# A change to a kernel

A Trainium2 kernel in raw Bass. Each change is traced through the code before it is run; then its result is given, and at the end why.

## The inputs

From the reference program:

~~~python
kernel_name = 'mk_conv_seq_d4_conv_nhwc256_r2_e030a0'
~~~

The reference program's inputs, by name, type and shape:

~~~text
x: float32 [4, 64, 128, 128]
L0_conv_w1: float32 [16, 64]
L0_conv_bn1_gamma: float32 [16]
L0_conv_bn1_beta: float32 [16]
L0_conv_bn1_mean: float32 [16]
L0_conv_bn1_var: float32 [16]
L0_conv_x_min: float32 [16, 4]
L0_conv_x_max: float32 [16, 4]
L0_conv_y_min: float32 [16, 4]
L0_conv_y_max: float32 [16, 4]
L0_conv_bn2_gamma: float32 [64]
L0_conv_bn2_beta: float32 [64]
L0_conv_bn2_mean: float32 [64]
L0_conv_bn2_var: float32 [64]
L1_conv_ln1_w: float32 [4, 64]
L1_conv_ln1_b: float32 [4, 64]
L1_conv_ln2_w: float32 [4, 64]
L1_conv_ln2_b: float32 [4, 64]
L1_conv_w1: float32 [4, 2, 64, 64]
L1_conv_w2: float32 [4, 2, 64, 64]
L1_conv_b1: float32 [4, 2, 64]
L1_conv_b2: float32 [4, 2, 64]
L1_conv_mlp_w1: float32 [4, 64, 256]
L1_conv_mlp_b1: float32 [4, 256]
L1_conv_mlp_w2: float32 [4, 256, 64]
L1_conv_mlp_b2: float32 [4, 64]
L2_conv_w1: float32 [16, 64]
L2_conv_bn1_gamma: float32 [16]
L2_conv_bn1_beta: float32 [16]
L2_conv_bn1_mean: float32 [16]
L2_conv_bn1_var: float32 [16]
L2_conv_x_min: float32 [16, 4]
L2_conv_x_max: float32 [16, 4]
L2_conv_y_min: float32 [16, 4]
L2_conv_y_max: float32 [16, 4]
L2_conv_bn2_gamma: float32 [64]
L2_conv_bn2_beta: float32 [64]
L2_conv_bn2_mean: float32 [64]
L2_conv_bn2_var: float32 [64]
L3_conv_w1: float32 [16, 64]
L3_conv_bn1_gamma: float32 [16]
L3_conv_bn1_beta: float32 [16]
L3_conv_bn1_mean: float32 [16]
L3_conv_bn1_var: float32 [16]
L3_conv_x_min: float32 [16, 4]
L3_conv_x_max: float32 [16, 4]
L3_conv_y_min: float32 [16, 4]
L3_conv_y_max: float32 [16, 4]
L3_conv_bn2_gamma: float32 [64]
L3_conv_bn2_beta: float32 [64]
L3_conv_bn2_mean: float32 [64]
L3_conv_bn2_var: float32 [64]
~~~

## The kernel

This version passes the check below. Parts that the changes do not touch are left out, as marked.

~~~python
from contextlib import ExitStack
import numpy as np
import concourse.bass as bass
from concourse import mybir
F32 = mybir.dt.float32
F16 = mybir.dt.float16
I32 = mybir.dt.int32
ALU = mybir.AluOpType
ACT = mybir.ActivationFunctionType
AX = mybir.AxisListType
P = 128
B, C = 4, 64
NB = 4
K = C // NB
HALF = P // 2
L = 4
HID = 256
HC = HID // P
KW = P // 2 + 1
THR = 0.01
BANK = 512
UNITS = 4 * B
RING = 8
U_ROWS = HALF // 4
U_CHUNKS = U_ROWS * P // BANK
BN1_EPS, BN2_EPS, LN_EPS = 1e-5, 1e-3, 1e-5
(DELTA_Z, DELTA, IDENT, DFT_W, DFT_H, DFT_HI, IDFT_E, IDFT_O, SYM_E, SYM_O, CENTRE,
 N_CONST) = range(12)
def z_rows():
    return np.arange(P).reshape(2, UNITS // B, U_CHUNKS, -1).transpose(1, 2, 0, 3).reshape(-1)
def row_frequencies():
    return np.arange(P).reshape(HALF, 2).T.reshape(-1)
def constants():
    n = np.arange(P)
    out = np.zeros((N_CONST, P, P))
    out[DELTA] = n[None, :] - n[:, None]
    out[DELTA_Z] = n[None, :] - z_rows()[:, None]
    out[IDENT] = np.eye(P)
    turn = 2 * np.pi * (np.outer(n, n) % P) / P
    out[DFT_H] = np.cos(turn)
    out[DFT_H][HALF + 1:] = -np.sin(turn[HALF + 1:])
# ... lines 42 to 50 stand in the diff
    real[0], real[HALF] = 1 / P, np.cos(turn[HALF]) / P
    imag = -2 * np.sin(turn[1:HALF]) / P
    out[IDFT_E][:KW], out[IDFT_E][KW:] = real, imag
    out[IDFT_O][0], out[IDFT_O][HALF] = real[0], real[HALF]
    out[IDFT_O][1:HALF], out[IDFT_O][KW:] = -imag, real[1:HALF]
    mirror = np.eye(P)[-n % P]
    mirror = mirror[kh][:, kh]
    out[SYM_E], out[SYM_O] = (np.eye(P) + mirror) / 2, (np.eye(P) - mirror) / 2
    for h in range(2):
        out[CENTRE][h * C:(h + 1) * C, h * C:(h + 1) * C] = np.eye(C) - 1 / C
    return out.astype(np.float32)
def chain(eng, sem, count, ins):
    count[0] += 1
    ins.then_inc(sem, 1)
    eng.wait_ge(sem, count[0])
def clear(nc, sems):
    nums = sorted(s.num for s in sems)
    starts = [n for n in nums if n - 1 not in nums]
    for a in starts:
        b = a
        while b in nums:
            b += 1
        nc.gpsimd.sem_clear(range(a, b))
def box_layer(nc, layer, const, w, turns, src, dst, zd, s_par, s_z_out):
    tag = f"box{layer}"
    par_before, z_before = 16 * layer * N_PAR, layer * 16 * UNITS // 4
    with ExitStack() as ctx:
        def sb(name, shape):
            return ctx.enter_context(nc.sbuf_tensor(f"{tag}_{name}", shape, F32))
        def psum(name):
            return ctx.enter_context(nc.psum_tensor(f"{tag}_{name}", [P, BANK], F32))
        def sem(name):
            return ctx.enter_context(nc.semaphore(f"{tag}_{name}"))
        banks = [psum(f"bank{i}") for i in range(8)]
# ... lines 85 to 95 left out
        zs = sb("zs", [P, 4, BANK])
# ... lines 97 to 109 left out
        s_step, s_sqrt, s_var = (sem(x) for x in ("step", "sqrt", "var"))
# ... lines 111 to 129 left out
        def steps(i):
# ... lines 131 to 137 left out
        with nc.Block() as block:
            @block.sync
            def _(sp):
# ... lines 141 to 146 left out
                def load_x(k, u):
                    for b in range(B):
                        sp.dma_start(x[:, u, b], src["pcq"](b)[:, bass.ds(k * NB, NB), :]).then_inc(s_x_ld[u], 16)
# ... lines 150 to 166 left out
                def group(i):
                    for l in range(steps(i)):
# ... lines 169 to 174 left out
                        sp.dma_start(dst(b)[:, bass.ds((i * 3 + u) * NB, NB), :], o[:, l % 4]).then_inc(s_out[l % 4], 16)
# ... lines 176 to 179 left out
            def _(pool):
# ... lines 181 to 193 left out
                def make_raw(i, u):
                    if not is_first_group(i):
                        pool.wait_ge(s_taps, i * 3 + u - 2)
                    for axis in range(2):
                        e = edges[:, axis, :, bass.ds((i * 3 + u) * NB, NB)]
                        d = delta[:, axis, None, None, :].broadcast_to([P, 2, NB, P])
                        ins = nc.gpsimd.tensor_tensor(raw[:, u, 2 * axis:2 * axis + 2], d,
                                                      e[:, :, :, None].broadcast_to([P, 2, NB, P]), ALU.add)
                    ins.then_inc(s_raw, 1)
                def group(i):
# ... lines 204 to 210 left out
                    else:
                        for u in range(steps(i) // B):
# ... lines 213 to 217 left out
            def _(dve):
                n = [0]
                V = nc.vector
                def make_taps(i, u, part):
# ... lines 222 to 226 left out
                    elif part == 1:
# ... lines 228 to 230 left out
                        V.tensor_copy(affine_k[:, u], affine[:, :, bass.ds(k * NB, NB)])
                        V.tensor_tensor(taps[:, u].rearrange("p a n i -> p a (n i)"), r[:, :, 0], r[:, :, 1],
                                        ALU.subtract).then_inc(s_taps, 1)
# ... lines 234 to 237 left out
                V.tensor_reduce(w1_half[:], ident[0:2 * K, 0:2 * K].rearrange("p (h k) -> p h k", h=2), AX.X, ALU.add)
                dve.wait_ge(s_bn1_turn, 1)
                chain(dve, s_step, n, V.tensor_copy(bn1c[:], banks[0][:, 0:4]))
                V.tensor_scalar(inv1c[:], bn1c[:, 0:1], BN1_EPS, None, ALU.add).then_inc(s_var, 1)
# ... lines 242 to 250 left out
                V.tensor_tensor(bias1[:, 1:2], bn1c[:, 3:4], bias1[:, 0:1], ALU.subtract).then_inc(s_bias1, 1)
                dve.wait_ge(s_w1_turn, 1)
                V.tensor_copy(w1bd[:], banks[0][:, 4:4 + 2 * K]).then_inc(s_w1, 1)
                def second_bn():
                    dve.wait_ge(s_par, par_before + 16 * N_PAR)
                    V.tensor_scalar(t2[:, 0, :], bn2[:, 3, :], BN2_EPS, None, ALU.add).then_inc(s_var, 1)
# ... lines 257 to 260 left out
                    V.tensor_tensor(t2[:, 1, :], edges[:, 0, 0, :], edges[:, 0, 1, :], ALU.subtract)
                    chain(dve, s_step, n, V.tensor_tensor(t2[:, 2, :], edges[:, 1, 0, :], edges[:, 1, 1, :],
                                                          ALU.subtract))
                    V.tensor_tensor(bias2, bn2[:, 1, :], bias2, ALU.subtract)
# ... lines 265 to 269 left out
                for t in range(0, UNITS, 2):
# ... lines 271 to 273 left out
                    V.tensor_scalar(zs[:, t % 4, :], banks[z_banks[t % 4]][:], bias1[:, 1:2], None, ALU.add
# ... lines 275 to 285 left out
                def group(i):
                    for l in range(steps(i)):
# ... lines 288 to 293 left out
                        V.tensor_tensor(summed[:, l % 2], pre[:, l % 2], res, ALU.add).then_inc(s_sum, 1)
# ... lines 295 to 299 left out
            def _(act):
# ... lines 301 to 327 left out
                def group(i):
                    for l in range(steps(i)):
# ... lines 330 to 333 left out
                        nc.scalar.activation(half1[:, l % 2], banks[l % 2].rearrange("p (n i) -> p n i", n=NB),
                                             ACT.Copy).then_inc(s_h1, 1)
# ... lines 336 to 342 left out
            def _(pe):
# ... lines 344 to 349 left out
                for t in range(UNITS):
# ... lines 351 to 353 left out
                    for j in range(U_CHUNKS):
                        mm = nc.tensor.matmul(banks[z_banks[t % 4]][j * 2 * K:(j + 1) * 2 * K, :], w1bd[:],
                                              xc[:, t % RING, j * BANK:(j + 1) * BANK], start=True, stop=True)
                    mm.then_inc(s_z_mm, 1)
                def first(i, l):
# ... lines 359 to 370 left out
                def second(i, l):
# ... lines 372 to 386 left out
                def group(i):
                    for l in range(steps(i)):
                        if l + 1 < steps(i) or not is_last_group(i):
                            first(*following(i, l))
                        second(i, l)
                pe.wait_ge(s_par, par_before + 16 * N_PAR)
                first(0, 0)
# ... lines 394 to 398 left out
def box_rows(nc, layer, const, w, src, dst, zd, table, kept, s_early, s_early_par, s_last, s_par, s_z_out):
# ... lines 400 to 402 left out
    with ExitStack() as ctx:
        def sb(name, shape):
            return ctx.enter_context(nc.sbuf_tensor(f"{tag}_{name}", shape, F32))
        def psum(name):
            return ctx.enter_context(nc.psum_tensor(f"{tag}_{name}", [P, BANK], F32))
        def sem(name):
            return ctx.enter_context(nc.semaphore(f"{tag}_{name}"))
        banks = [psum(f"bank{i}") for i in range(8)]
# ... lines 411 to 424 left out
        work = sb("work", [P, 16, BANK])
# ... lines 426 to 430 left out
        s_step, s_sqrt, s_var = (sem(n) for n in ("step", "sqrt", "var"))
        s_image = {t: sem(f"image{t}") for t in range(UNITS // 2, UNITS)}
        s_turn, s_rows_dve, s_rows_act = sem("turn"), sem("rows_dve"), sem("rows_act")
# ... lines 434 to 445 left out
        with nc.Block() as block:
            @block.sync
            def _(sp):
                for t in range(UNITS // 2, UNITS):
# ... lines 450 to 452 left out
                    hs = slice((3 - g) * P // 4, (4 - g) * P // 4)
# ... lines 454 to 456 left out
                def load_taps(k):
                    for a in range(2):
                        first = table[a * C + k * NB:a * C + (k + 1) * NB, :]
                        stretch = bass.AP(first.tensor, first.offset, [[1, P], [2 * P, NB], [1, P]])
# ... lines 461 to 502 left out
            def _(dve):
                n = [0]
                V = nc.vector
                V.tensor_reduce(w1_half[:], ident[0:2 * K, 0:2 * K].rearrange("p (h k) -> p h k", h=2), AX.X, ALU.add)
                dve.wait_ge(s_early_par, 16 * (2 + 4 * P // K))
                V.tensor_scalar(inv1c[:], bn1c[:, 0:1], BN1_EPS, None, ALU.add).then_inc(s_var, 1)
# ... lines 509 to 516 left out
                V.tensor_tensor(bias1[:, 1:2], bn1c[:, 3:4], bias1[:, 0:1], ALU.subtract).then_inc(s_bias1, 1)
                dve.wait_ge(s_w1_turn, 1)
                V.tensor_copy(w1bd[:], banks[0][:, 4:4 + 2 * K]).then_inc(s_w1, 1)
                def make_table():
                    dve.wait_ge(s_par, par_before + 16 * N_PAR)
                    V.tensor_scalar(t2[:, 0, :], bn2[:, 3, :], BN2_EPS, None, ALU.add).then_inc(s_var, 1)
                    dve.wait_ge(s_ends, 16 * 4)
                    for m in range(2):
                        ins = V.tensor_scalar(ramps[:, m], line[:], ends[:, m:m + 1], None, ALU.add)
# ... lines 526 to 529 left out
                    V.tensor_tensor(ramps[:, 0], ramps[:, 0], ramps[:, 1], ALU.subtract).then_inc(s_table, 1)
                def second_bn():
# ... lines 532 to 535 left out
                    V.tensor_tensor(t2[:, 1, :], edges[:, 0, 0, :], edges[:, 0, 1, :], ALU.subtract)
                    chain(dve, s_step, n, V.tensor_tensor(t2[:, 2, :], edges[:, 1, 0, :], edges[:, 1, 1, :],
                                                          ALU.subtract))
                    V.tensor_tensor(bias2, bn2[:, 1, :], bias2, ALU.subtract)
# ... lines 540 to 542 left out
                def z_out(t):
# ... lines 544 to 546 left out
                    V.tensor_scalar(zs[:, t % 4], banks[z_banks[t % 2]][:], bias1[:, 1:2], None, ALU.add
# ... lines 548 to 566 left out
                for s in range(STEPS):
# ... lines 568 to 570 left out
                    V.tensor_tensor(summed[:, s % 2], pre[:, s % 2], x[:, :, :, s].rearrange("p b h -> p (b h)"), ALU.add
# ... lines 572 to 574 left out
            def _(act):
# ... lines 576 to 590 left out
                for t in range(UNITS + 1):
                    if t < UNITS:
                        for j in (0, 2):
# ... lines 594 to 596 left out
                            nc.scalar.activation(reverse(rows[:, t % 2, j]), four(banks[turn_banks[j]]), ACT.Copy
# ... lines 598 to 603 left out
                def first_out(f):
# ... lines 605 to 611 left out
                    nc.scalar.activation(half1[:, k % 2, :, b], four(banks[f % 2]), ACT.Copy).then_inc(s_h1, 1)
# ... lines 613 to 626 left out
            def _(pe):
# ... lines 628 to 658 left out
                def first(f):
# ... lines 660 to 667 left out
                def second(s):
# ... lines 669 to 679 left out
                for f in range(B):
                    first(f)
                for s in range(STEPS):
                    if s + B < STEPS:
                        first(s + B)
                    second(s)
# ... lines 686 to 694 left out
HB = 8
BLOCKS = P // HB
SH = 2 * HB
LOADS = 4
INVERSES = HALF // HB
# ... lines 700 to 735 left out
def first_kw(i):
    return HALF if i == 0 else 4 * (i - 1)
# ... lines 738 to 741 left out
def strip_pieces(k, u):
    if not u:
        return [(0, SH * k, SH)]
    return [(0, 113 - SH * k, SH)] if k else [(0, 113, SH - 1), (SH - 1, HALF, 1)]
# ... lines 746 to 765 left out
def root_step(nc, dve, step, n, view, j):
    V = nc.vector
    total, total_sq, v, r = (view(q) for q in range(4))
    if j:
        dve.wait_ge(step, n[0])
    if j == 0:
        ins = V.scalar_tensor_tensor(out=v, in0=total, scalar=-1.0 / (C * C), in1=total, op0=ALU.mult, op1=ALU.mult)
    elif j == 1:
        ins = V.scalar_tensor_tensor(out=v, in0=total_sq, scalar=1.0 / C, in1=v, op0=ALU.mult, op1=ALU.add)
    elif j == 2:
        ins = V.tensor_scalar(v, v, 0.0, LN_EPS, ALU.max, ALU.add)
    elif j == 3:
        ins = V.tensor_scalar(r.bitcast(I32), v.bitcast(I32), -0.5, float(RSQRT_GUESS), ALU.mult, ALU.add)
    elif j in (4, 8):
        ins = V.tensor_tensor(total, r, r, ALU.mult)
    elif j == 5:
        ins = V.tensor_tensor(total, total, v, ALU.mult)
    elif j == 6:
        ins = V.scalar_tensor_tensor(out=total, in0=total, scalar=-10.0 / 3.0, in1=total, op0=ALU.add, op1=ALU.mult)
    elif j == 7:
        ins = V.scalar_tensor_tensor(out=r, in0=total, scalar=5.0, in1=r, op0=ALU.add, op1=ALU.mult)
    elif j == 9:
        ins = V.scalar_tensor_tensor(out=total, in0=total, scalar=-0.5 * CUBIC ** 3, in1=v, op0=ALU.mult, op1=ALU.mult)
    else:
        ins = V.scalar_tensor_tensor(out=r, in0=total, scalar=1.5 * CUBIC, in1=r, op0=ALU.add, op1=ALU.mult)
    n[0] += 1
    return ins.then_inc(step, 1)
def afno_layers(nc, const, w, src, dst, kept, early, s_early, s_early_par, s_last):
    with ExitStack() as ctx:
        def sb(name, shape, dtype=F32):
            return ctx.enter_context(nc.sbuf_tensor(f"a_{name}", shape, dtype))
        def sem(name):
            s = ctx.enter_context(nc.semaphore(f"a_{name}"))
            sems.append(s)
            return s
        def psum(name, cols=BANK):
            return ctx.enter_context(nc.psum_tensor(f"a_{name}", [P, cols], F32))
# ... lines 803 to 809 stand in the diff
        taken = [0]
        def third(cols):
            a = taken[0]
            taken[0] += cols
            assert taken[0] <= P * C
            return images[:, 2, a:a + cols]
        g = sb("g", [P, KW, 2, C])
        iy = g[:].rearrange("p k r c -> p (k r) c")
        hidden = third(2 * HC * 2 * BANK).rearrange("p (r j q) -> p r j q", r=2, j=HC)
        delta = third(BANK)
        y2, yc = (third(2 * BANK).rearrange("p (r q) -> p r q", r=2) for _ in range(2))
        sq = sb("sq", [P, SH, C])
        odd = sb("odd", [P, HB, C])
        upper = sb("upper", [P, C, SH])
        stage = sb("stage", [P, 2, SH, C])
        xf = sb("xf", [P, BANK])
        o1 = sb("o1", [P, BANK])
        o2 = sb("o2", [P, 3, 4, 2, C])
        mag = sb("mag", [P, 2, 4, 2, C])
        ends = sb("ends", [P, 2, 2, C])
        stat = sb("stat", [P, 4, SETS, 2, 2 * SH])
        ident = kept["ident"]
        dft_w = kept["dft_w"]
        dft_h, dft_hi, idft_e, idft_o, sym_e, sym_o = (
            sb(n, [P, P]) for n in ("dft_h", "dft_hi", "idft_e", "idft_o", "sym_e", "sym_o"))
        mix1_fold, mix2 = sb("mix1_fold", [P, L, P]), sb("mix2", [P, L, P])
        mix1_b, mix1_b0 = sb("mix1_b", [P, L]), sb("mix1_b0", [P, L])
        mix2_b = sb("mix2_b", [P, L, 2 * C])
        up_fold, up_b, up_b2 = third(L * HID).rearrange("p (l q) -> p l q", l=L), sb("up_b", [P, L, HC]), sb("up_b2", [P, L, HC])
        down, down_b = third(L * HC * C).rearrange("p (l j c) -> p l j c", l=L, j=HC), sb("down_b", [P, L])
        ln1, ln2 = sb("ln1", [P, L, 2]), sb("ln2", [P, L, 2])
        room = hidden[:].rearrange("p r j q -> p (r j q)")
        mix1, mix1_s = (room[:, i * L * P:(i + 1) * L * P].rearrange("p (l q) -> p l q", l=L) for i in range(2))
        up, up_s = (room[:, (2 + 2 * i) * L * P:(4 + 2 * i) * L * P].rearrange("p (l q) -> p l q", l=L) for i in range(2))
        centre = room[:, 6 * L * P:6 * L * P + P]
        s_const, s_wscaled, s_wfold, s_wready = (sem(n) for n in ("const", "wscaled", "wfold", "wready"))
        s_w = sem("w")
        s_raw = [sem(f"raw{i}") for i in range(2)]
        s_spill, s_reload = [sem(f"spill{i}") for i in range(8)], [sem(f"reload{i}") for i in range(8)]
        s_stage_out = [sem(f"stage_out{i}") for i in range(2)]
        s_stage = sem("stage")
        s_step, s_act_step = sem("step"), sem("act_step")
        s_sq, s_sq_read, s_root, s_y, s_fold = (sem(n) for n in ("sq", "sq_read", "root", "y", "fold"))
# ... lines 853 to 859 stand in the diff
        def four(a):
            return a.rearrange("p (a b) -> p a b", a=4)
        def rows(a):
            return a.rearrange("p (h c) -> p h c", c=C)
        def squares_of(r, kind, u):
# ... lines 865 to 874 stand in the diff
            return 16 * (n + 1) * len(strip_pieces(k, u))
        def staged(k, u, n):
            i = stored_count(n)
            return 16 * (SETS * i + k + 1 + (i + 1 if u else 0))
        def strip_of(n, k, u):
            row = strip_row(k, u)
            return stage[:, u] if fresh(n) and n > -2 else x[:, row:row + SH]
        def copy_spectrum(i, copy, negate, eng, step, count):
            ps, cs = four(bank[i % 4]), slice(4 * i, 4 * i + 4)
            re, im = ps[:, :, 0:KW].rearrange("p c k -> p k c"), ps[:, :, KW:P].rearrange("p c k -> p k c")
            copy(g[HALF:P, 1:KW - 1, 0, cs], im[HALF:P])
            chain(eng, step, count, negate(g[HALF:P, :, 1, cs], re[HALF:P]))
            copy(g[0:HALF + 1, :, 0, cs], re[0:HALF + 1])
            return copy(g[0:HALF + 1, 1:KW - 1, 1, cs], im[0:HALF + 1])
        def periods():
            for n in range(-2, RUNS + 1):
                for q in range(BLOCKS if n < RUNS else 2):
                    yield n, q
        def parts(n, q, s, inverse, forward, spectrum, backward):
            for u in parts_in(q, s):
                if u < U_FORWARD:
                    if 0 <= n < RUNS:
                        inverse(n, INVERSES // 2 + u)
                elif 0 <= n + 1 < RUNS:
                    if u < U_SPECTRUM:
                        forward(n + 1, u - U_FORWARD)
                    elif u < U_BACKWARD:
# ... lines 902 to 906 left out
        with nc.Block() as block:
            @block.sync
            def _(sp):
                def load_raw(n):
                    if n >= 0:
                        sp.wait_ge(s_iw, INVERSES * n + 1)
                    for i in range(LOADS):
                        cs = slice(i * C // LOADS, (i + 1) * C // LOADS)
                        sp.dma_start(y[n % 2][:, cs, :], src[image_of(n + 2)][:, cs, :]).then_inc(s_raw[n % 2], 16)
# ... lines 916 to 936 left out
                for t, i in ((ident, IDENT), (dft_w, DFT_W), (dft_h, DFT_H), (dft_hi, DFT_HI), (idft_e, IDFT_E),
# ... lines 938 to 972 left out
            def _(pool):
# ... lines 974 to 999 left out
                def inverse(n, j):
                    pool.wait_ge(s_odd, INVERSES * n + j + 1)
                    pool.wait_ge(s_even, INVERSES * n + j + 1)
                    lo, m = 120 - HB * j, HB if j else HB - 1
                    if j == 0:
                        G.tensor_tensor(x[:, P - 1:P], x[:, P - 1:P], odd[:, HB - 1:HB], ALU.add)
                    if j in POOL_ODD:
                        G.tensor_tensor(x[:, HB * j:HB * j + HB], x[:, HB * j:HB * j + HB], odd[:, ::-1], ALU.add)
                    G.tensor_tensor(x[:, lo:lo + m], x[:, lo:lo + m], odd[:, 0:m], ALU.subtract).then_inc(s_x_up, 1)
# ... lines 1009 to 1030 left out
                def fold(n, k, half):
                    number, m = SETS * (n + 2) + k, SH if k else SH - 1
                    yn, here = y[n % 2], slice(113 - SH * k, 113 - SH * k + m)
                    mirrored = slice(P - here.start, P - here.stop, -1)
                    if half == 0:
                        pool.wait_ge(s_y, 2 * number + 2)
                        if k == 0:
                            G.tensor_copy(yn[:, :, HALF:HALF + 1], upper[:, :, SH - 1:SH])
                        G.tensor_tensor(yn[:, :, here], yn[:, :, mirrored], upper[:, :, 0:m], ALU.subtract)
                    else:
                        G.tensor_tensor(yn[:, :, mirrored], yn[:, :, mirrored], upper[:, :, 0:m], ALU.add
# ... lines 1042 to 1046 left out
                def masked(n, j):
                    before, mask = N_CHUNK * n, mask_of(j)
                    kw, lo = first_kw(j), 1 if j < 2 else 0
# ... lines 1050 to 1052 left out
                    if j > 0:
                        for r in range(2):
                            to = slice(r * HALF + kw + lo, r * HALF + kw + 4)
                            ins = G.tensor_tensor(y[n % 2][:, :, to].rearrange("p c k -> p k c"), o2[:, j % 3, lo:4, r],
                                                  mask[:, lo:4], ALU.mult)
# ... lines 1058 to 1077 left out
            def _(dve):
                count = [0]
# ... lines 1080 to 1089 left out
                def fold_weights():
                    for l in range(L):
                        dve.wait_ge(s_wfold, l + 1)
                        V.tensor_copy(mix1_fold[:, l], bank[l][:, 0:P])
                        V.tensor_copy(up_fold[:, l], bank[l][:, P:P + HID])
                        V.scalar_tensor_tensor(out=mix1_b0[:, l:l + 1], in0=bank[l][:, P + HID:P + HID + 1], scalar=float(P),
                                               in1=mix1_b[:, l:l + 1], op0=ALU.mult, op1=ALU.add)
                        V.tensor_tensor(up_b2[:, l], bank[l][:, P + HID + 1:P + HID + 1 + HC], up_b[:, l], ALU.add
                                        ).then_inc(s_wready, 1)
                def inverse(n, j):
                    ev, od = rows(bank[2 * (j % 2)]), rows(bank[2 * (j % 2) + 1])
                    here, lo, m = slice(HB * j, HB * j + HB), 120 - HB * j, HB if j else HB - 1
# ... lines 1102 to 1105 left out
                    V.tensor_tensor(x[:, here], ev, x[:, here], ALU.add)
                    V.tensor_tensor(x[:, lo:lo + m], ev[:, ::-1][:, 0:m], x[:, lo:lo + m], ALU.add).then_inc(s_even, 1)
# ... lines 1108 to 1112 left out
                    row = slice(HB * j + HB - m, HB * j + HB)
                    V.tensor_tensor(x[:, row], od[:, 0:m][:, ::-1], x[:, row], ALU.add).then_inc(s_x, 1)
                def forward(n, i):
                    if i % 2 == 0:
                        if i == 0:
                            if n:
                                dve.wait_ge(s_iw, INVERSES * n)
                            V.memset(g[0:HALF, 0:KW:KW - 1, 1, :], 0.0)
                            V.memset(g[HALF:P, 0:KW:KW - 1, 0, :], 0.0).then_inc(s_zero, 1)
                            dve.wait_ge(s_zero, 2 * n + 1)
                        dve.wait_ge(s_fw, GROUPS * n + i + 1)
                        copy_spectrum(i, V.tensor_copy, lambda o, a: V.tensor_scalar(o, a, -1.0, None, ALU.mult),
                                      dve, s_step, count).then_inc(s_g_dve, 1)
                def spectrum(n, t):
                    m1, before = y[n % 2], N_CHUNK * n
                    if t == 0:
                        dve.wait_ge(s_g_dve, GROUPS // 2 * (n + 1))
                        dve.wait_ge(s_g_act, GROUPS // 2 * (n + 1))
                        V.memset(g[HALF:HALF + 1, 0:KW:KW - 1, 1, :], 0.0).then_inc(s_zero, 1)
                    j = t - 2
                    if 0 <= j < N_CHUNK:
                        k = chunk(j)
                        dve.wait_ge(s_mix2, before + j + 1)
                        if j >= 3:
                            dve.wait_ge(s_masked, before + j - 2)
                        V.tensor_tensor(o2[:, j % 3, 0:k].rearrange("p k r c -> p k (r c)"), four(bank[3])[:, 0:k],
                                        mix2_b[:, layer_of(n), None, :].broadcast_to([P, k, P]), ALU.add
                                        ).then_inc(s_o2, 1)
                    if t == 10:
                        dve.wait_ge(s_sym, n + 1)
                        V.tensor_copy(m1[:, :, 0:KW:KW - 1].rearrange("p c k -> p k c"),
                                      bank[1][:, 0:2 * C].rearrange("p (k c) -> p k c", k=2)).then_inc(s_ends, 1)
                    for j in ((t - 3,) if t < N_CHUNK + 1 else (t - 3, t - 2)):
                        if 0 <= j < N_CHUNK:
                            masks(n, j)
                def masks(n, j):
                    before = N_CHUNK * n
                    k, top = chunk(j), mask_of(j)
                    dve.wait_ge(s_o2, before + j + 1)
                    if before + j >= 3:
                        dve.wait_ge(s_masked, before + j - 2)
                    V.tensor_reduce(top[:, 0:k], o2[:, j % 3, 0:k].rearrange("p k r c -> p k c r"), AX.X, ALU.max,
                                    apply_absolute_value=True).then_inc(s_top, 1)
# ... lines 1156 to 1172 stand in the diff
                    V.tensor_tensor(x[:, row:row + HB], rows(result), x[:, row:row + HB], ALU.add).then_inc(s_res, 1)
                def sum_up(r, kind, u, part):
                    if kind == 1:
                        n, k = divmod(r + 1, SETS)
                        row = strip_row(k, u)
                        strip = x[:, row:row + SH]
                    else:
                        n, k = divmod(r + 7, SETS)
                        n -= 2
                        strip = strip_of(n, k, u)
                    to = stat[:, part, r % SETS, kind - 1, u * SH:(u + 1) * SH]
                    if part == 0:
                        if kind == 1:
                            dve.wait_ge(s_x_up if u or k == 1 else s_x, INVERSES * n + 2 * k + 2)
                        elif fresh(n):
                            dve.wait_ge(s_stage, 2 * (SETS * fresh_count(n) + k) + u + 1)
                        else:
                            dve.wait_ge(s_res, BLOCKS * n + 4 * k + 2 * u + 2)
                        V.tensor_reduce(to, strip, AX.X, ALU.add)
                    else:
                        dve.wait_ge(s_sq, squares_before(r, kind, u) + 1)
                        V.tensor_reduce(to, squares_of(r, kind, u), AX.X, ALU.add).then_inc(s_sq_read, 1)
                def root(r, js):
                    lo, hi = 0 if has_second(r + 1) else 1, 2 if has_first(r + 7) else 1
                    if js[0] == 0:
                        dve.wait_ge(s_sq_read, squares_before(r + 1))
                        if has_second(r - 3):
# ... lines 1200 to 1202 left out
                    for j in js:
                        root_step(nc, dve, s_step, count, lambda p: stat[:, p, r % SETS, lo:hi, :], j)
                        if j == ROOT_STEPS - 1:
                            dve.wait_ge(s_step, count[0])
# ... lines 1207 to 1253 left out
            def _(act):
                A = nc.scalar.activation
                count = [0]
                def inverse(n, j):
# ... lines 1258 to 1261 left out
                    A(odd[:].rearrange("p h c -> p (h c)"), bank[2 * (j % 2) + 1][:], ACT.Copy).then_inc(s_odd, 1)
                def forward(n, i):
                    if i % 2 == 1:
                        if i == 1:
                            act.wait_ge(s_zero, 2 * n + 1)
                        act.wait_ge(s_fw, GROUPS * n + i + 1)
                        copy_spectrum(i, lambda o, a: A(o, a, ACT.Copy), lambda o, a: A(o, a, ACT.Copy, scale=-1.0),
                                      act, s_act_step, count).then_inc(s_g_act, 1)
                def spectrum(n, t):
                    before, l = N_CHUNK * n, layer_of(n)
                    j = t - 1
                    if 0 <= j < N_CHUNK:
                        cols = chunk(j) * P
                        if j == 0:
                            act.wait_ge(s_wready, l + 1)
                        act.wait_ge(s_mix1, before + j + 1)
                        if before + j >= 2:
                            act.wait_ge(s_mix2, before + j - 1)
                        if j == 1 and n:
                            act.wait_ge(s_x_up, INVERSES * n)
                        first = 0
                        if j == 1:
                            A(o1_of(j)[:, 0:1], bank[2][:, 0:1], ACT.Relu, bias=mix1_b0[:, l:l + 1])
                            first = 1
                        A(o1_of(j)[:, first:cols], bank[2][:, first:cols], ACT.Relu, bias=mix1_b[:, l:l + 1]
                          ).then_inc(s_o1, 1)
                    if t < N_CHUNK:
                        cols = chunk(t) * P
                        act.wait_ge(s_fh, before + t + 1)
                        if t >= 1:
# ... lines 1292 to 1303 stand in the diff
                    if j == 0 and i >= 2:
                        act.wait_ge(s_down, i - 1)
                    A(hidden[:, i % 2, j], wide[:], ACT.Gelu, bias=up_b2[:, l, j:j + 1]).then_inc(s_hid, 1)
                def operand(i):
                    act.wait_ge(s_tr, i + 1)
                    if i >= 2:
                        act.wait_ge(s_up, HC * (i - 1))
                    A(yc[:, i % 2], turned[:], ACT.Copy).then_inc(s_yc, 1)
                def mlp_delta(i):
                    l = layer_of(i // BLOCKS)
                    act.wait_ge(s_down, i + 1)
                    if i >= 1:
                        act.wait_ge(s_back, i)
                    A(delta[:], result[:], ACT.Identity, bias=down_b[:, l:l + 1]).then_inc(s_delta, 1)
                def square(r, kind, u):
                    if kind == 1:
                        n, k = divmod(r + 1, SETS)
                        act.wait_ge(s_x_up if u or k == 1 else s_x, INVERSES * n + 2 * k + 2)
                        row = strip_row(k, u)
                        strip = x[:, row:row + SH]
                    else:
                        n, k = divmod(r + 7, SETS)
                        n -= 2
                        if fresh(n):
                            act.wait_ge(s_stage, 2 * (SETS * fresh_count(n) + k) + u + 1)
                        else:
                            act.wait_ge(s_res, BLOCKS * n + 4 * k + 2 * u + 2)
# ... lines 1331 to 1336 left out
                    A(squares_of(r, kind, u), strip, ACT.Square).then_inc(s_sq, 1)
                def fill_stage(n, k, u):
# ... lines 1339 to 1345 left out
                    for a, h, m in strip_pieces(k, u):
                        ins = A(strip_of(n, k, u)[:, a:a + m], y[n % 2][:, :, h:h + m].rearrange("p c h -> p h c"), ACT.Copy)
# ... lines 1348 to 1373 left out
                        gelu(Q, 1)
                    if q not in CLOSED and 0 <= Q - 1 < BLOCKS * RUNS:
                        mlp_delta(Q - 1)
                    parts(n, q, 3, inverse, forward, spectrum, backward)
                    if q in CLOSED and 0 <= Q < BLOCKS * RUNS:
                        gelu(Q, 1)
                    if q == 12:
                        for strip in strips_at(n, q)[1:]:
                            square(*strip)
                    if q in CLOSED and 0 <= Q - 1 < BLOCKS * RUNS:
                        mlp_delta(Q - 1)
                    if q % 4 == 0:
                        m, k = (n, q // 4 - 1) if q else (n - 1, SETS - 1)
                        if -2 <= m and m + 2 < RUNS and fresh(m):
                            fill_stage(m, k, 1)
            @block.tensor
            def _(pe):
                M = nc.tensor.matmul
                pe.wait_ge(s_const, 16 * 8)
                for l in range(L):
                    pe.wait_ge(s_wscaled, 2 * l + 2)
                    M(bank[l][:, 0:P], centre, mix1_s[:, l], start=True, stop=True)
                    M(bank[l][:, P:P + HID], centre, up_s[:, l], start=True, stop=True)
                    M(bank[l][:, P + HID:P + HID + 1], mix1[0:C, l], ln1[0:C, l, 1:2], start=True, stop=True)
                    for j in range(HC):
                        mm = M(bank[l][:, P + HID + 1 + j:P + HID + 2 + j], up[0:C, l, j * P:(j + 1) * P], ln2[0:C, l, 1:2],
                               start=True, stop=True)
# ... lines 1401 to 1408 stand in the diff
                    ev, od = bank[2 * (j % 2)], bank[2 * (j % 2) + 1]
                    low = P - HB - HB * j + 1
                    M(ev[:], idft_e[:], iy[:, HB * j:HB * j + HB], start=True, stop=True)
                    if j == 0:
                        M(od[:, (HB - 1) * C:], idft_e[:], iy[:, HALF:HALF + 1], start=True, stop=True)
                    high = min(low + HB, P)
                    M(od[:, 0:(high - low) * C], idft_o[:], iy[:, low:high], start=True, stop=True).then_inc(s_iw, 1)
                def forward(n, i):
                    if i == 0:
                        pe.wait_ge(s_fold, SETS * (n + 1))
                        if n:
                            pe.wait_ge(s_x, INVERSES * n - 1)
                        else:
                            pe.wait_ge(s_wready, L)
                    if i == 2 and n:
                        pe.wait_ge(s_x, INVERSES * n)
                    if i >= 4:
                        pe.wait_ge((s_g_dve, s_g_act)[i % 2], GROUPS // 2 * n + i // 2 - 1)
                    for c in range(4):
                        mm = M(bank[i % 4][:, c * P:(c + 1) * P], y[n % 2][:, 4 * i + c, :], dft_w[:], start=True, stop=True)
                    mm.then_inc(s_fw, 1)
                def spectrum(n, t):
                    before, l = N_CHUNK * n, layer_of(n)
                    def first_mix(j):
                        pe.wait_ge(s_xf, before + j + 1)
                        if j >= 1:
                            pe.wait_ge(s_o1, before + j)
                        cols = chunk(j) * P
                        M(bank[2][:, 0:cols], mix1_fold[:, l], xf[:, 0:cols], start=True, stop=True).then_inc(s_mix1, 1)
                    def second_mix(j):
# ... lines 1439 to 1441 left out
                        for k in range(chunk(j)):
                            mm = M(bank[3][:, k * P:(k + 1) * P], o1_of(j)[:, k * P:(k + 1) * P], mix2[:, l],
                                   start=True, stop=True)
                        mm.then_inc(s_mix2, 1)
                    if t == N_CHUNK:
                        second_mix(t - 2)
                    if 0 <= t - 1 < N_CHUNK:
                        first_mix(t - 1)
                    if t < N_CHUNK:
                        if t == 0:
                            pe.wait_ge(s_g_dve, GROUPS // 2 * (n + 1))
                            pe.wait_ge(s_g_act, GROUPS // 2 * (n + 1))
                            pe.wait_ge(s_zero, 2 * n + 2)
                        else:
                            pe.wait_ge(s_xf, before + t)
                        for k in range(chunk(t)):
                            mm = M(bank[0][:, k * P:(k + 1) * P], g[:, first_kw(t) + k].rearrange("p r c -> p (r c)"),
                                   dft_h[:], start=True, stop=True)
                        mm.then_inc(s_fh, 1)
                    if t >= 2 and t != N_CHUNK:
                        second_mix(t - 2)
                    if t == 8:
                        pe.wait_ge(s_masked, before + 2)
                        M(bank[1][:, 0:2 * C], sym_e[:], ends[:, :, 0, :], start=True, stop=False)
                        M(bank[1][:, 0:2 * C], sym_o[:], ends[:, :, 1, :], start=False, stop=True).then_inc(s_sym, 1)
                def backward(n, i):
                    if i == 0:
# ... lines 1469 to 1476 stand in the diff
                            for odd_kh in range(2):
                                kh = slice(odd_kh * HALF, (odd_kh + 1) * HALF)
                                mm = M(bank[2 * (i % 2) + odd_kh][to, c * HALF:(c + 1) * HALF], y[n % 2][kh, 8 * i + c, to],
                                       dft_hi[kh, 0:HALF], start=True, stop=True)
                    mm.then_inc(s_ih, 1)
                def mlp_up(i, j):
                    l = layer_of(i // BLOCKS)
                    pe.wait_ge(s_yc, i + 1)
                    if i or j:
                        pe.wait_ge(s_hid, HC * i + j)
                    for half in range(2):
                        cs = slice(half * C, (half + 1) * C)
                        mm = M(wide[:, half * BANK:(half + 1) * BANK], up_fold[cs, l, j * P:(j + 1) * P], yc[cs, i % 2],
                               start=True, stop=True)
                    mm.then_inc(s_up, 1)
                def mlp_down(i):
                    l = layer_of(i // BLOCKS)
                    pe.wait_ge(s_hid, HC * (i + 1))
                    if i:
                        pe.wait_ge(s_res, i)
                    for j in range(HC):
                        for half in range(2):
                            mm = M(result[half * C:(half + 1) * C, :], down[:, l, j, :],
                                   hidden[:, i % 2, j, half * BANK:(half + 1) * BANK], start=j == 0, stop=j == HC - 1)
                    mm.then_inc(s_down, 1)
                def turn(i):
# ... lines 1503 to 1513 left out
                def turns(Q):
                    if 0 <= Q - 2 < BLOCKS * RUNS:
                        turn_back(Q - 2)
                    if 0 <= Q + 1 < BLOCKS * RUNS:
                        turn(Q + 1)
# ... lines 1519 to 1542 left out
def build(nc, ins, out):
# ... lines 1544 to 1557 left out
    with nc.semaphore("par") as s_par, ExitStack() as ctx:
        s_z_out = [ctx.enter_context(nc.semaphore(f"z_out{i}")) for i in range(4)]
        s_early = [ctx.enter_context(nc.semaphore(f"early{i}")) for i in range(2)]
        s_early_par, s_last = (ctx.enter_context(nc.semaphore(n)) for n in ("early_par", "last"))
        box_layer(nc, 0, const, edges(part["L0_conv"], "x", "y"), True,
                  channels_first(x), lambda b: turned[b], z[0], s_par, s_z_out)
        with nc.sbuf_tensor("images", [P, B, P * C], F32) as images, nc.sbuf_tensor("ident", [P, P], F32) as ident, \
                nc.sbuf_tensor("dft_w", [P, P], F32) as dft_w:
# ... lines 1566 to 1577 left out
def kernel(**inputs):
# ... lines 1579 to 1582 left out
    arrays = {n: np.ascontiguousarray(inputs[n]) for n in names}
# ... lines 1584 to 1590 left out
~~~

## The check

Each version is built for the chip and then run in the instruction-level simulator with its race detector on. The run must end, and the outputs must be finite and agree with the reference within bounds. A version can fail by a data race, a semaphore race, a deadlock, NaN or inf, wrong values, a read of memory that it has not written, or a refusal by the build. The simulator fills memory that was never written with NaN and refuses most reads of bytes that still belong to an earlier tile.

## Change 1, to the kernel above

~~~diff
--- before.py
+++ after.py
@@ -42,9 +42,11 @@
     kh = row_frequencies()
     out[DFT_H] = out[DFT_H][:, kh]
     quarter = HALF // 2
-    out[DFT_HI][:, 0:quarter] = np.cos(turn[kh, 0:quarter])
-    out[DFT_HI][:, quarter:HALF - 1] = np.sin(turn[kh, P - quarter + 1:])
-    out[DFT_HI][:, HALF - 1] = np.where(kh % 2, np.sin(turn[kh, P - quarter]), np.cos(turn[kh, quarter]))
+    even, odd, low, mid = kh[:HALF], kh[HALF:], n[:quarter], np.arange(P - quarter + 1, P + 1)
+    out[DFT_HI][:HALF, 0:HALF] = np.hstack([np.sin(turn[even][:, mid % P]), np.cos(turn[even][:, low])])
+    out[DFT_HI][:HALF, quarter - 1] = np.cos(turn[even, quarter])
+    out[DFT_HI][HALF:, 0:HALF] = np.hstack([np.cos(turn[odd][:, low]), np.sin(turn[odd][:, mid % P])])
+    out[DFT_HI][HALF:, HALF - 1] = np.sin(turn[odd, P - quarter])
     out[DFT_W][:, :KW] = np.cos(turn[:, :KW]) / P
     out[DFT_W][:, KW:] = -np.sin(turn[:, 1:KW - 1]) / P
     real = 2 * np.cos(turn[:KW]) / P
@@ -803,7 +805,8 @@
         sems = []
         wide = psum("wide", 2 * BANK)
         turned, result = psum("turned"), psum("result")
-        bank = [psum(f"bank{i}") for i in range(4)]
+        pair = [ctx.enter_context(nc.psum_tensor(f"a_pair{i}", [P, 2 * BANK], F32)) for i in range(2)]
+        bank = [pair[i // 2][:, i % 2 * BANK:(i % 2 + 1) * BANK] for i in range(4)]
         images = kept["images"]
         x = images[:, B - 1].rearrange("p (h c) -> p h c", c=C)
         y = [images[:, i].rearrange("p (c q) -> p c q", q=P) for i in range(2)]
@@ -853,7 +856,7 @@
         s_zero, s_fw, s_g_dve, s_g_act = (sem(n) for n in ("zero", "fw", "g_dve", "g_act"))
         s_fh, s_xf, s_mix1, s_o1, s_mix2, s_o2 = (sem(n) for n in ("fh", "xf", "mix1", "o1", "mix2", "o2"))
         s_top, s_masked, s_sym, s_ends = (sem(n) for n in ("top", "masked", "sym", "ends"))
-        s_ih, s_even_rows, s_iy = sem("ih"), sem("even_rows"), [sem("iy_dve"), sem("iy_act")]
+        s_ih, s_first_half, s_iy = sem("ih"), sem("first_half"), sem("iy")
         s_iw, s_odd, s_even, s_x, s_x_up = (sem(n) for n in ("iw", "odd", "even", "x", "x_up"))
         s_y2, s_tr, s_yc, s_up, s_hid, s_down, s_delta, s_back, s_res = (
             sem(n) for n in ("y2", "tr", "yc", "up", "hid", "down", "delta", "back", "res"))
@@ -865,10 +868,12 @@
             return mag[:].rearrange("p t k r c -> p (t k r) c") if in_mag(r, kind, u) else sq[:]
         def o1_of(j):
             return odd[:].rearrange("p h c -> p (h c)") if j % 2 else o1[:]
-        def even_rows_of(i):
-            return (o1 if i % 2 else xf)[:].rearrange("p (c h) -> p h c", h=HALF)
-        def of_kh(i, odd_kh):
-            return bank[2 * (i % 2) + odd_kh].rearrange("p (c h) -> p h c", h=HALF)
+        def first_half_of(i):
+            return (o1 if i % 2 else xf)[:].rearrange("p (t c h) -> p t c h", t=2, c=8)
+        def iy_rows(i, start, *steps):
+            return bass.AP(iy.tensor, start * C + 8 * i, [[2 * KW * C, P], *([step * C, count] for step, count in steps), [1, 8]])
+        def of_kh(i):
+            return pair[i % 2][:].rearrange("p (k c t h) -> p k c t h", k=2, c=8, t=2)
         def mask_of(j):
             return mag[:, j % 3 // 2, :, j % 3 % 2]
         def spilled(k, u, n):
@@ -1156,17 +1161,14 @@
                     dve.wait_ge(s_top, 2 * (before + j) + 1)
                     V.tensor_scalar(top[:, 0:k], top[:, 0:k], THR, None, ALU.is_gt).then_inc(s_top, 1)
                 def backward(n, i):
-                    e, o, cs, quarter = even_rows_of(i), of_kh(i, 1), slice(8 * i, 8 * i + 8), HALF // 2
+                    quarter = HALF // 2
                     dve.wait_ge(s_ih, C // 8 * n + i + 1)
-                    dve.wait_ge(s_even_rows, C // 8 * n + i + 1)
-                    for t in range(2):
-                        lo = (0, P - quarter + 1)[t]
-                        V.tensor_tensor(iy[:, lo:lo + quarter - t, cs], e[:, quarter * t:quarter * (t + 1) - t],
-                                        o[:, quarter * t:quarter * (t + 1) - t], ALU.add)
-                    V.tensor_copy(iy[:, P - quarter, cs], o[:, HALF - 1])
-                    V.tensor_tensor(iy[:, quarter + 1:HALF + 1, cs][:, ::-1], e[:, 0:quarter], o[:, 0:quarter], ALU.subtract)
-                    V.tensor_tensor(iy[:, HALF + 1:P - quarter, cs][:, ::-1], o[:, quarter:HALF - 1], e[:, quarter:HALF - 1],
-                                    ALU.subtract).then_inc(s_iy[0], 1)
+                    dve.wait_ge(s_first_half, C // 8 * n + i + 1)
+                    first = first_half_of(i).rearrange("p t c h -> p t h c")
+                    second = of_kh(i)[:, :, :, 0, :].rearrange("p t c h -> p t h c")
+                    V.tensor_tensor(iy_rows(i, 0, [P - quarter + 1, 2], [1, quarter]), first, second[:, ::-1], ALU.add)
+                    V.tensor_tensor(iy_rows(i, P - quarter - 1, [1 - quarter, 2], [-1, quarter]), first[:, ::-1], second,
+                                    ALU.subtract).then_inc(s_iy, 1)
                 def residual(i):
                     row = block_row(i % BLOCKS)
                     dve.wait_ge(s_back, i + 1)
@@ -1292,12 +1294,13 @@
                             act.wait_ge(s_mix1, before + t)
                         A(xf[:, 0:cols], bank[0][:, 0:cols], ACT.Copy).then_inc(s_xf, 1)
                 def backward(n, i):
-                    cs, quarter = slice(8 * i, 8 * i + 8), HALF // 2
+                    quarter = HALF // 2
                     act.wait_ge(s_ih, C // 8 * n + i + 1)
                     if i >= 2:
-                        act.wait_ge(s_iy[0], C // 8 * n + i - 1)
-                    A(even_rows_of(i)[:], of_kh(i, 0), ACT.Copy).then_inc(s_even_rows, 1)
-                    A(iy[:, quarter, cs], of_kh(i, 0)[:, HALF - 1], ACT.Copy).then_inc(s_iy[1], 1)
+                        act.wait_ge(s_iy, C // 8 * n + i - 1)
+                    ends_of_kh = bass.AP(pair[i % 2], quarter - 1, [[2 * BANK, P], [BANK + quarter, 2], [HALF, 8]])
+                    A(iy_rows(i, quarter, [HALF, 2]), ends_of_kh, ACT.Copy)
+                    A(first_half_of(i), of_kh(i)[:, :, :, 1, :], ACT.Copy).then_inc(s_first_half, 1)
                 def gelu(i, j):
                     l = layer_of(i // BLOCKS)
                     act.wait_ge(s_up, HC * i + j + 1)
@@ -1401,8 +1404,7 @@
                     mm.then_inc(s_wfold, 1)
                 def inverse(n, j):
                     if j == 0:
-                        pe.wait_ge(s_iy[0], C // 8 * (n + 1))
-                        pe.wait_ge(s_iy[1], C // 8 * (n + 1))
+                        pe.wait_ge(s_iy, C // 8 * (n + 1))
                     elif j >= 2:
                         pe.wait_ge(s_x, INVERSES * n + j - 1)
                         pe.wait_ge(s_odd, INVERSES * n + j - 1)
@@ -1469,8 +1471,7 @@
                         pe.wait_ge(s_masked, N_CHUNK * (n + 1))
                         pe.wait_ge(s_ends, n + 1)
                     if i >= 2:
-                        pe.wait_ge(s_iy[0], C // 8 * n + i - 1)
-                        pe.wait_ge(s_iy[1], C // 8 * n + i - 1)
+                        pe.wait_ge(s_iy, C // 8 * n + i - 1)
                     for c in range(8):
                         for part in range(2):
                             to = slice(part * HALF, (part + 1) * HALF)
~~~

### Trace

1. Inventory, in diff order.
 - Constants: `DFT_HI` columns 0..63 are laid out anew, differently for even-frequency rows 0..63 and odd-frequency rows 64..127.
 - PSUM: four one-bank tensors become `pair[0..1]` of 1024 fp32, and `bank[i]` becomes a slice of one.
 - Semaphores: `s_even_rows` and the two `s_iy` become `s_first_half` and one `s_iy`.
 - Helpers: `first_half_of` (o1/xf), `iy_rows` (hand-built pattern over `g`), and `of_kh` (over a pair).
 - DVE `backward`: five instructions become two.
 - ACT `backward`: it makes a two-row ends copy, then a half copy.
 - PE `inverse` and `backward`: each pair of waits becomes one.

2. Constants. quarter = 32 and `mid` = 97..128, so `mid % P` = 97..127, 0. Even rows hold sin(97..127) in columns 0..30, cos(32) in column 31 and cos(0..31) in 32..63. Odd rows hold cos(0..31) in 0..31, sin(97..127) in 32..62 and sin(96) in 63. Column 31 of the even rows and column 63 of the odd rows were sin(0), and the two single-column assignments replace them. Each hstack is 64 by 64, so the shapes agree.

3. PSUM space and bank boundaries. `wide` takes 2 banks, `turned` and `result` 1 each, and the pairs 4, for 8 in all. `bank[i]` begins at column 0 or 512 of its pair, so `M(bank[2 * (i % 2) + odd_kh][to, c * HALF:(c + 1) * HALF]` still stays in one 2 KiB bank. `bank[0..3]` are now views, and the printed uses (slices, `four`, `rows`, `ev[:]`) are all forms that a view takes.

4. What `of_kh(i)` names. 1024 = 2·8·2·32, so h = 32. k=0,t=0 is even sin97..127 then cos32, and k=0,t=1 is even cos0..31. k=1,t=0 is odd cos0..31, and k=1,t=1 is odd sin97..127 then sin96. `first_half_of` receives t=1, which is E-cos and then O-sin, 2·8·32 = 512 elements, the size of xf and o1. `second` is t=0, which is E-sin and then O-cos.

5. DVE add: `iy_rows(i, 0, [P - quarter + 1, 2], [1, quarter])` with `second[:, ::-1]`. The first group, positions 0..31, gets E-cos + O-cos. The second group starts at 97 and reaches 128: 97..127 get O-sin + E-sin, as before. Position 128 gets sin96 + cos32, a meaningless but finite sum. Is 128 in bounds? A row has 2·65 = 130 positions. The highest address at i=7 is 128·64 + 63 = 8255, below 8320.

6. Who reads position 128, which is `g[:, 64, 0]`? `inverse` reads 0..63, 64, and `low:high` with high at most 128, exclusive; j=0 reads 121..127 and j=7 reads 65..72. The next `forward` rewrites it: `V.memset(g[HALF:P, 0:KW:KW - 1, 0, :], 0.0)` covers partitions 64..127, and `copy(g[0:HALF + 1, :, 0, cs], ...)` covers 0..64. The earlier spectrum reads end before backward, by `pe.wait_ge(s_masked, N_CHUNK * (n + 1))`. The stray value is never consumed.

7. DVE subtract: start 95, steps [-31,2],[-1,32]. The t=0 group writes 95 down to 64, and t=1 writes 64 down to 33. Values: t=0 is O-sin − E-sin, right for 95..65 (95−h mirrors 97+h, sum 192, giving odd minus even). The t=1 group is E-cos − O-cos, right for 64..33. Position 64 is named twice: first with sin96 − cos32 (t=0, h=31), then with E-cos0 − O-cos0 (t=1, h=0). Which one stays? In the pattern's order the t=1 element comes 8 elements later. The operands are fp32 and one is in PSUM, and the Trainium skill caps fp32 `tensor_tensor` at 1×, one element per cycle in a stream, so the later, correct value lands last. The skill's warning on repeated destinations concerns DMA. It does not say how a simulator orders them, so some risk remains.

8. Do the 8 channels line up? The output's inner `[1, 8]` matches `c` innermost after "p t c h -> p t h c". All three shapes are [128,2,32,8], with three free dims each. The passing Pool `raw` add already uses three unmergeable free dims. The one PSUM input per instruction keeps the VectorE rule. `second` spans two banks, and the skill allows reading several banks in one instruction.

9. ACT ends copy. Offset 31 with steps 544 and 64 gives 31 + 64c, which is even cos32, and 575 + 64c = 512 + 63 + 64c, which is odd sin96. Destinations are `iy_rows(i, quarter, [HALF, 2])`, positions 32 and 96. The DVE instructions write 0..31, 33..95 and 97..128, so neither is overwritten. The pattern's row steps are 1024 and 8320, exactly one tensor row, as dim 0 requires.

10. Visibility of the ends copy. It carries no increment; `s_first_half` is raised by the following ACT instruction. ScalarE is strict FIFO, and the passing `copy_spectrum` likewise leaves its first `copy` without one. That habit alone proves nothing, but the skill gives ACT in-order execution, and the increment fires at the later instruction's completion. DVE waits `s_first_half` at 8n+i+1 and raises `s_iy`, and PE `inverse` waits `s_iy` at 8(n+1). Both ACT and DVE writes are therefore behind that one wait.

11. Bank collisions, now that both engines read both banks of a pair. i=0: ACT reads pair 0 and raises `s_first_half` to 1; DVE starts on pair 0 only then. While DVE reads pair 0, ACT may read pair 1 (i=1). i=2: PE waits `s_iy` >= 1 before writing pair 0, which implies DVE 0 and both ACT instructions 0 are done. i=7: PE waits for 6, covering i=5 on pair 1. For i=0 and 1 PE is held by `s_masked` and `s_ends`, unchanged.

12. Reuse of xf and o1. ACT at i=2 waits `s_iy` >= 8n+1, so DVE has read xf of i=0. At i=0 and 1, `s_ih` lies behind the end of the spectrum. After i=7 the inverse waits for all `s_iy`, and the later xf write follows that through `s_iw` and `s_zero`.

13. Counts. `s_iy` and `s_first_half` each rise once per i, 8 per n, matching `C // 8 * n`. Each has one producer engine. Removing `s_iy[1]` leaves no printed wait on it.

14. Weighing. The algebra, bounds and waits close. The riskiest access is the doubly named position 64, which the order `[1 - quarter, 2], [-1, quarter]` settles with the correct value last. If an implementation reordered writes, wrong values would follow. The forecast is a pass.

Verdict before the run: it passes the check (chance of passing: 82 in 100).

### Result

The version was refused by the build.

~~~text
AssertionError: TensorTensor output 0 (a_g): the access pattern [[8320, 128], [-1984, 2], [-64, 32], [1, 8]] ([step, count] pairs, steps in elements) names some elements more than once. No semaphore wait can go between two writes of one instruction, and bass does not define which of them stays (an accumulating DMA loses additions). Name each element once, or split the instruction into several, each waiting for the one before to complete.
  line 1082, in afno_layers: @block.vector
  line 1219, in _: parts(n, q, 0, inverse, forward, spectrum, backward)
  line 909, in parts: backward(n + 1, u - U_BACKWARD)
  line 1170, in backward: V.tensor_tensor(iy_rows(i, P - quarter - 1, [1 - quarter, 2], [-1, quarter]), first[:, ::-1], second,
~~~

## Trying a fix

Trace step 7 found it: position 64 is named by both groups of `iy_rows`. The message's [-1984, 2] and [-64, 32] are those 31- and 32-row steps of 64 elements. The t=0 group must stop at 65, which one regular pattern cannot express, so the subtraction needs two instructions.

~~~diff
--- before.py
+++ after.py
@@ -1168,5 +1168,7 @@
                     second = of_kh(i)[:, :, :, 0, :].rearrange("p t c h -> p t h c")
                     V.tensor_tensor(iy_rows(i, 0, [P - quarter + 1, 2], [1, quarter]), first, second[:, ::-1], ALU.add)
-                    V.tensor_tensor(iy_rows(i, P - quarter - 1, [1 - quarter, 2], [-1, quarter]), first[:, ::-1], second,
+                    V.tensor_tensor(iy_rows(i, P - quarter - 1, [-1, quarter - 1]), first[:, 1, 0:quarter - 1],
+                                    second[:, 0, 0:quarter - 1], ALU.subtract)
+                    V.tensor_tensor(iy_rows(i, HALF, [-1, quarter]), first[:, 0], second[:, 1],
                                     ALU.subtract).then_inc(s_iy, 1)
                 def residual(i):
~~~

The first subtraction names 95 down to 65 and the second 64 down to 33, so no element repeats, and the meaningless sin96 − cos32 is no longer written. Neither reads the other's output, and `s_iy` still rises once, on the last one, as before the change. Shapes are [128, 31, 8] and [128, 32, 8]. The remaining risk is a second refusal at the ACT copies, which are built after the vector block, or at the stray position 128. Chance of passing: 87 in 100.

The patched version passed the check.

The run confirms that, with position 64 named once, the build accepts the version and the outputs agree; the patched version was not run on a chip. The patch cures the fault for the check and adds no wait. DVE `backward` now has three instructions, against two in change 1 and five before it. One reading in the cause is false: "31- and 32-row steps". [-1984, 2] steps 31 rows, but [-64, 32] steps one row and names 32 rows.

## Why change 1 failed

An engine instruction's output must name each element once, whichever value would stay; the rule comes from the build's message. The Trainium skill's DMA page gives the like rule for one DMA's destination. Before the change, `iy[:, quarter + 1:HALF + 1, cs]` and `iy[:, HALF + 1:P - quarter, cs]` were written by two instructions, over positions 33 to 64 and 65 to 95, so no element was shared.

On a chip. The build refuses this version, so no program exists and nothing reaches a chip.

The trace in hindsight. Step 7 had the fault in hand: "Position 64 is named twice". It then closed on the stream order of a 1× `tensor_tensor`, and on the remark that the skill's warning on repeated destinations "concerns DMA". A throughput tier does not say that a doubly named output is accepted or which write stays. That the skill's rule is written for DMA was taken to mean that an engine instruction may name an element twice, which does not follow.

Step 14 carried this only as a risk of wrong values, never as a reason for the build to refuse. The outer step `1 - quarter` moves 31 rows while the inner dim covers 32, which shows the overlap at once.

Steps 5 and 9 hold: the addition's groups lie 97 rows apart, with position 128 spare but named once, and the ends copy names positions 32 and 96 once each. Neither needed mending.

To carry over. When several writes are merged into one instruction through a hand-built output pattern, compare each outer step with the span of the dims inside it. An element named twice is a build refusal in this builder, even if the correct value would come last.
